# A change to a kernel

A Trainium2 kernel in Tile. Each change is traced through the code before it is run; then its result is given, and at the end why.

## The inputs

From the reference program:

~~~python
kernel_name = 'mk_decoder_postln_d4_seqx_r8_1b4884'
~~~

The reference program's inputs, by name, type and shape:

~~~text
x: float32 [128, 64, 128]
ctx_1024: float32 [128, 64, 128]
mask_BxS2_ik0: int32 [128, 64]
mask_Bx1xSxS2_bk0: bool [128, 1, 64, 64]
L0_attn_gate_w: float32 [128, 8]
L0_attn_gate_b: float32 [8]
L0_attn_w1: float32 [8, 128, 512]
L0_attn_b1: float32 [8, 512]
L0_attn_w2: float32 [8, 512, 128]
L0_attn_b2: float32 [8, 128]
L0_xattn_Wq: float32 [128, 128]
L0_xattn_bq: float32 [128]
L0_xattn_Wk: float32 [128, 128]
L0_xattn_bk: float32 [128]
L0_xattn_Wv: float32 [128, 128]
L0_xattn_bv: float32 [128]
L0_ffn_W1: float32 [512, 128]
L0_ffn_b1: float32 [512]
L0_ffn_W2: float32 [128, 512]
L0_ffn_b2: float32 [128]
L1_attn_Wq: float32 [128, 128]
L1_attn_Wk: float32 [128, 128]
L1_attn_Wv: float32 [128, 128]
L1_attn_Wo: float32 [128, 128]
L1_attn_lambda_q1: float32 [8]
L1_attn_lambda_k1: float32 [8]
L1_attn_lambda_q2: float32 [8]
L1_attn_lambda_k2: float32 [8]
L1_xattn_W_q: float32 [128, 128]
L1_xattn_W_k: float32 [128, 128]
L1_xattn_W_v: float32 [128, 128]
L1_xattn_b_v: float32 [128]
L1_xattn_W_o: float32 [128, 128]
L1_xattn_b_o: float32 [128]
L1_ffn_router_w: float32 [32, 128]
L1_ffn_router_b: float32 [32]
L1_ffn_weights1: float32 [32, 128, 32]
L1_ffn_bias1: float32 [32, 32]
L1_ffn_weights2: float32 [32, 32, 128]
L1_ffn_bias2: float32 [32, 128]
L2_attn_Wq: float32 [128, 128]
L2_attn_Wk: float32 [64, 128]
L2_attn_Wv: float32 [64, 128]
L2_attn_Wo: float32 [128, 128]
L2_attn_bo: float32 [128]
L2_xattn_q_w: float32 [128, 128]
L2_xattn_q_b: float32 [128]
L2_xattn_k_w: float32 [128, 128]
L2_xattn_k_b: float32 [128]
L2_xattn_v_w: float32 [128, 128]
L2_xattn_v_b: float32 [128]
L2_ffn_dw_kernel: float32 [128, 1, 3]
L2_ffn_dw_bias: float32 [128]
L2_ffn_pw_w: float32 [128, 128]
L2_ffn_pw_b: float32 [128]
L2_ffn_router_w: float32 [8, 128]
L2_ffn_router_b: float32 [8]
L2_ffn_expert_w: float32 [8, 128, 128]
L2_ffn_expert_b: float32 [8, 128]
L2_ffn_out_w: float32 [128, 128]
L2_ffn_out_b: float32 [128]
L2_ffn_norm_w: float32 [128]
L2_ffn_ff_down_w: float32 [32, 128]
L2_ffn_ff_down_b: float32 [32]
L2_ffn_ff_up_w: float32 [128, 32]
L2_ffn_ff_up_b: float32 [128]
L3_attn_W_qkva: float32 [384, 128]
L3_attn_gamma: float32 [128]
L3_xattn_Wq: float32 [128, 128]
L3_xattn_bq: float32 [128]
L3_xattn_Wk: float32 [128, 128]
L3_xattn_bk: float32 [128]
L3_xattn_Wv: float32 [128, 128]
L3_xattn_bv: float32 [128]
L3_xattn_Wo: float32 [128, 128]
L3_xattn_bo: float32 [128]
L3_ffn_wg: float32 [128, 8]
L3_ffn_W1: float32 [8, 128, 512]
L3_ffn_b1: float32 [8, 512]
L3_ffn_W2: float32 [8, 512, 128]
L3_ffn_b2: float32 [8, 128]
~~~

## The kernel

This version passes the check below. Parts that the changes do not touch are left out, as marked.

~~~python
import math
from contextlib import ExitStack
import numpy as np
import concourse.bass as bass
import concourse.tile as tile
from concourse import mybir
from concourse.masks import make_identity
from concourse._compat import with_exitstack
F32 = mybir.dt.float32
F16 = mybir.dt.float16
BF16 = mybir.dt.bfloat16
I32 = mybir.dt.int32
# ... lines 13 to 18 left out
P = 128
B, S, D = 128, 64, 128
NTOK = B * S
TPC = 4
CT = TPC * P
BPC = CT // S
NC = NTOK // CT
H, HD = 16, 8
FF, FK = 512, 4
# ... lines 28 to 32 left out
GT = 256
NG = 2 * NTOK // GT + E8 - 1
# ... lines 35 to 42 left out
SPACES = {
    "big": (8 * 512, 3), "qx": (8 * CT // 2, 3), "vx": (BPC * 8 * 34 + 32, 2), "e": (1024, 2),
    "wts": (11 * P, 2), "tab": (1024, 2), "qk": (2 * CT, 2), "w": (BPC * (S + 2), 11), "t": (256, 4),
# ... lines 46 to 50 left out
LAYER_WEIGHTS = ["l0x", "l0f", "l1a", "l1x", "l1f", "l2a", "l2x", "l2f", "l3a", "l3x"]
# ... lines 52 to 55 left out
def _rope_tables():
# ... lines 57 to 62 left out
    sc = (sv[None, :] ** power[:, None]).astype(f32)
    sc = np.concatenate([sc, sc], axis=-1)
    c, s = np.cos(freqs), np.sin(freqs)
    rows = [np.tile(t.T, (H, 1))[_PERM] for t in (c * sc, s * sc, c * (1.0 / sc), s * (1.0 / sc))]
    return np.stack(rows, 1).astype(f32)
def _constants():
# ... lines 69 to 73 left out
    vm2 = (par[:, None] == np.arange(2)[None]).astype(f32)
# ... lines 75 to 77 left out
    group = np.broadcast_to(np.arange(NG), (P, NG)).astype(f32)
    ids = np.arange(NTOK // P)[None, :, None] * P + p[:, None, None] + NTOK * np.arange(2)
    out["small"] = np.concatenate([vm2, rev8, rev32, iota8, group, p[:, None], ids.transpose(0, 2, 1).reshape(P, -1)], 1).astype(f32)
# ... lines 81 to 87 left out
    out["alibi"] = alibi.reshape(S, 16, CT).astype(f16)
    n, i = np.arange(8)[:, None, None], np.arange(2)[None, None, :]
    shift = np.broadcast_to(((i == np.arange(16)[:, None, None, None] // 8) & (n == np.arange(16)[:, None, None, None] % 8))[..., None], (16, 8, 2, 2, 256))
    out["shift"] = (SHIFT_K * shift.reshape(16, 16, CT)).astype(f16)
    out["padq"] = np.full((1, 8 * CT), KEEP_Q, f16)
# ... lines 93 to 106 left out
for _n, _w in (("vm2", 2), ("rev8", 8), ("rev32", 32), ("iota8", 8), ("group", NG), ("part", 1), ("ids", 2 * NTOK // P)):
# ... lines 108 to 123 left out
_WEIGHTS = {
# ... lines 125 to 130 left out
    "l0x": lambda i: [_square(i["L0_xattn_Wq"])],
# ... lines 132 to 135 left out
    "l2a": lambda i: _heads(
        [i["L2_attn_Wq"].T] + [np.repeat(i[f"L2_attn_W{n}"].reshape(8, HD, D), 2, axis=0).reshape(P, D).T for n in "kv"] + [i["L2_attn_Wo"].T]
# ... lines 138 to 148 left out
_NBLOCKS = {"l0x": 1, "l0f": 8, "l1a": 6, "l1x": 2, "l1f": 8, "l2a": 4, "l2x": 1, "l2f": 11, "l3a": 3, "l3x": 2}
_COLS = [
    ("l0xbq", 1, lambda i: i["L0_xattn_bq"][:, None]),
# ... lines 152 to 171 left out
_ROWS = [
    ("l0xbv", lambda i: i["L0_xattn_bv"]),
    ("l0fb2", lambda i: i["L0_ffn_b2"]),
# ... lines 175 to 188 left out
    at, o = {}, 0
    for n, w in names_widths:
        at[n] = (o, o + w)
# ... lines 192 to 212 left out
def tile_decoder(ctx: ExitStack, tc: tile.TileContext, a, out):
    nc = tc.nc
    const = ctx.enter_context(tc.tile_pool(name="const", bufs=1))
    space = ctx.enter_context(tc.tile_pool(name="space", bufs=2))
    sm = ctx.enter_context(tc.tile_pool(name="sm", bufs=2))
    psA = ctx.enter_context(tc.tile_pool(name="psA", bufs=2, space=PSUM))
    psB = ctx.enter_context(tc.tile_pool(name="psB", bufs=4, space=PSUM))
    dram = ctx.enter_context(tc.tile_pool(name="dram", bufs=1, space=DRAM))
    mm = nc.tensor.matmul
    V, A, G = nc.vector, nc.scalar, nc.gpsimd
# ... lines 223 to 229 left out
    def work(tag, shape=(P, 512), name=None, dt=F32):
        tag, name = tag if tag in SPACES else OWN.get(tag, "w"), name or tag
        width, bufs = SPACES[tag]
        t = space.tile([P, width], F32, tag=tag, name=name, bufs=bufs)
        n = math.prod(shape[1:])
        t = t if dt == F32 else t.bitcast(dt)
        t = t[: shape[0], :n]
        if len(shape) > 2:
            ax = "abc"[: len(shape) - 1]
            t = t.rearrange(f"p ({' '.join(ax)}) -> p {' '.join(ax)}", **dict(zip(ax[1:], shape[2:])))
        return t
    X = [const.tile([P, TPC, D], F32, tag=f"x{c}", name=f"x{c}") for c in range(NC)]
    for c in range(NC):
        nc.sync.dma_start(out=X[c], in_=x_in[c])
# ... lines 244 to 258 left out
    def col(n):
        return cols[:, _COL_AT[n][0] : _COL_AT[n][1]]
    def row(n):
        return rows[:, _ROW_AT[n][0] : _ROW_AT[n][1]]
    def sc(n):
        return small[:, _SMALL[n][0] : _SMALL[n][1]]
# ... lines 265 to 268 left out
    def bank(name):
        return psB.tile([P, 512], F32, tag="m", name=name)
    def transposed(src, name, bias=None, scale=None, pad=False):
        ps = bank(f"{name}_ps")
        for t in range(TPC):
            nc.tensor.transpose(ps[:, t * P : (t + 1) * P], src[:, t, :], ident)
        dst = work(name)
        if bias is not None:
            A.activation(dst, ps, AF.Identity, bias=bias)
        elif scale is not None:
            A.activation(dst, ps, AF.Identity, scale=scale)
        else:
            A.copy(dst, ps)
        return dst
# ... lines 283 to 292 left out
    def layernorm(c, r, store=False):
        st = sm.tile([P, TPC, 6], F32, tag="lnst", name="lnst")
        mv = sm.tile([P, TPC, 2], F32, tag="lnmv", name="lnmv")
        for t in range(TPC):
            V.bn_stats(st[:, t, :], r[:, t, :])
        for t in range(TPC):
            V.bn_aggr(mv[:, t, :], st[:, t, :])
# ... lines 300 to 303 left out
        G.tensor_tensor(X[c], r, y[:, :, None].to_broadcast([P, TPC, D]), ALU.mult)
        if store:
            nc.sync.dma_start(out=out_v[c], in_=X[c])
    def with_bias(c, name):
        xb = work("xb", (P, TPC, D))
        G.tensor_tensor(xb, X[c], row(name)[:, None, :].to_broadcast([P, TPC, D]), ALU.add)
        return xb
    def add_norm(c, y, base=None):
        r = work("r", (P, TPC, D))
        V.tensor_tensor(r, y.rearrange("p (t d) -> p t d", t=TPC), X[c] if base is None else base, ALU.add)
        layernorm(c, r)
    def pipelined(items, first, second, before=None):
        st = {}
        last = len(items) - 1
        def slot(n):
            if n == 0 and before:
                before()
            if n <= last:
                st[n] = first(items[n])
            if n:
                second(items[n - 1], st.pop(n - 1))
        return [lambda n=n: slot(n) for n in range(last + 2)]
    def staged(items, *stages):
        def slot(n):
            parts = [stages[k](items[n - k]) for k in range(len(stages)) if 0 <= n - k < len(items)]
            while parts:
                parts = [p for p in parts if next(p, parts) is not parts]
        return [lambda n=n: slot(n) for n in range(len(items) + len(stages) - 1)]
    def spread(items, stage, every):
        active = []
        def slot(n):
            if n % every == 0:
                active.append(stage(items[n // every]))
# ... lines 337 to 342 left out
    def first_of(l, n, revn, shape, name, s=None, oh=None):
        m = sm.tile([*shape, 1], F32, tag=f"fo_m{shape[1]}_{n}", name=f"{name}_m")
        full = [*shape, n]
        V.tensor_reduce(m[:, :, 0], l, AX.X, ALU.max)
# ... lines 347 to 350 left out
        V.tensor_tensor(s, s, sc(revn)[:, None, :].to_broadcast(full), ALU.mult)
        k = sm.tile([*shape, 1], F32, tag=f"fo_k{shape[1]}_{n}", name=f"{name}_k")
        V.tensor_reduce(k[:, :, 0], s, AX.X, ALU.max)
        V.tensor_tensor(oh, s, k.to_broadcast(full), ALU.is_equal)
        return oh, m
    def logits(srcT, w, n, bias, name):
        ps = bank(f"{name}_ps")
# ... lines 358 to 361 left out
        V.tensor_tensor(l, v, bias[:, None, :].to_broadcast([P, TPC, n]), ALU.add)
        return l
    def top2(l, name):
# ... lines 365 to 371 left out
        A.activation(d, d, AF.Tanh, scale=0.5)
# ... lines 373 to 389 left out
    k0_dram = dram.tile([NC, P, CT], F32, tag="k0_dram", name="k0_dram")
    k_dram = dram.tile([NC, 3, 2, P, CT], F16, tag="k_dram", name="k_dram")
# ... lines 392 to 394 left out
    def context(c):
# ... lines 396 to 398 left out
        k = bank("k_ps")
        mm(k, w_ctx[:, 0, :], cT, start=True, stop=True)
        k0 = work("k0")
        A.activation(k0, k, AF.Identity, bias=col("l0xbk"))
        nc.sync.dma_start(out=k0_dram[c], in_=k0)
        t = work("qx", (P, 6, CT), "kk", F16)
        for n, bias in enumerate((None, "l2xbk", "l3xbk")):
            k = bank("k_ps")
            mm(k, w_ctx[:, 1 + n, :], cT, start=True, stop=True)
            split(t[:, 2 * n : 2 * n + 2], 1, k, bias and col(bias))
        nc.sync.dma_start(out=k_dram[c].rearrange("n s p t -> p (n s) t"), in_=t)
        vo = work("vx", (P, TPC, 4 * D), "vo")
        for t in range(TPC):
            v = bank("v_ps")
            mm(v, cT[:, t * P : (t + 1) * P], w_ctx[:, 4:8, :].rearrange("p n d -> p (n d)"), start=True, stop=True)
            (A.copy if t % 2 else V.tensor_copy)(vo[:, t, :], v)
        dst = v_dram[c * CT : (c + 1) * CT].rearrange("(t p) n d -> p t (n d)", p=P)
        nc.sync.dma_start(out=dst, in_=vo)
    NT = NTOK // P
    def tmp(name, shape=(P, NT), dt=F32):
        return sm.tile(list(shape), dt, tag=f"nt_{name}", name=f"nt_{name}", bufs=1)
    def moe_top2():
        buf = dram.tile([NG * GT, XW], F32, tag="moe_x", name="moe_x")
        yt = dram.tile([2 * NTOK, D], F32, tag="moe_y", name="moe_y")
        rows_p = NG * GT // P
# ... lines 424 to 431 left out
        def gate(c, xT):
            ps = bank("lg_ps")
            for t in range(TPC):
                mm(ps[:, t * E8 : (t + 1) * E8], xT[:, t * P : (t + 1) * P], col("gatew"), start=True, stop=True)
            v = ps[:, : TPC * E8].rearrange("p (t e) -> p t e", t=TPC)
            V.tensor_tensor(lg[:, c * TPC : (c + 1) * TPC, :], v, row("gateb")[:, None, :].to_broadcast([P, TPC, E8]), ALU.add)
        for f in pipelined(range(NC), lambda c: transposed(X[c], "xT"), gate):
# ... lines 439 to 442 left out
        wt = tmp("wt", (P, 2, NT))
        d = tmp("d")
        V.tensor_tensor(d, m1[:, :, 0], m2[:, :, 0], ALU.subtract)
        A.activation(wt[:, 0], d, AF.Sigmoid)
        A.activation(wt[:, 1], d, AF.Sigmoid, scale=-1.0)
# ... lines 448 to 450 left out
        inn, tot = bank("in_ps"), bank("tot_ps")
        mm(inn, sq[:, 1, :], ohf, start=True, stop=True)
        mm(tot, sq[:, 2, :], ohf, start=True, stop=True)
        ahead, one = work("ahead", full), tmp("one")
# ... lines 455 to 459 left out
        cnt, last, gi = tmp("cnt", (P, E8)), tmp("last", (P, E8)), tmp("gi", (P, E8), I32)
# ... lines 461 to 469 left out
        slot, si = tmp("slot"), tmp("si", (P, 2, NT), I32)
        for n, o in enumerate((o1, o2)):
            V.tensor_tensor(o, o, ahead, ALU.mult)
            V.tensor_reduce(slot, o, AX.X, ALU.add)
            V.tensor_copy(si[:, n], slot)
        of = tmp("of", (P, NG))
        wi = tmp("wi", (P, NG), dt=I32)
        le = work("big", (P, NG, E8), "le")
        V.tensor_tensor(le, last[:, None, :].to_broadcast([P, NG, E8]), sc("group")[:, :, None].to_broadcast([P, NG, E8]), ALU.is_le)
        V.tensor_reduce(of, le, AX.X, ALU.add)
        V.tensor_scalar(of, of, float(E8 - 1), float(P), ALU.min, ALU.mult)
        V.tensor_scalar(wi, of, sc("part"), None, ALU.add)
        ids = sc("ids").rearrange("p (n t) -> p n t", n=2)
        def send(c):
            for n in range(2):
                x = work(f"send{n}", (P, TPC, XW))
                V.tensor_copy(x[:, :, :D], X[c])
                V.tensor_copy(x[:, :, D], ids[:, n, c * TPC : (c + 1) * TPC])
                for t in range(TPC):
                    k = c * TPC + t
                    scatter(buf, si[:, n, k : k + 1], x[:, t, :], NG * GT, "moe_x")
# ... lines 491 to 502 left out
        def hidden(g):
            x, w = XG.pop(g), W_[g]
            to = sm.tile([P, GT // P], I32, tag="moe_to", name="moe_to", bufs=3)
            V.tensor_copy(to, x[:, :, D])
            ps = bank("xT_ps")
            for j in range(GT // P):
                nc.tensor.transpose(ps[:, j * P : (j + 1) * P], x[:, j, :D], ident)
            xT = work("xT", (P, GT))
            V.tensor_copy(xT, ps[:, :GT])
            hT = work("e", (P, FK, GT), "hT")
            ps = psA.tile([P, FK, GT], F32, tag="s", name="h_ps")
            for k in range(FK):
                mm(ps[:, k, :], w[:, k * P : (k + 1) * P], xT, start=True, stop=True)
            b = FF + FK * D
            for k in range(FK):
                A.activation(hT[:, k, :], ps[:, k, :], AF.Gelu_apprx_tanh, bias=w[:, b + k : b + k + 1])
            return hT, to
        def output(g, state):
            (hT, to), w = state, W_.pop(g)
            y = bank("y")
            for j in range(GT // P):
                for k in range(FK):
                    mm(y[:, j * P : (j + 1) * P], hT[:, k, j * P : (j + 1) * P], w[:, FF + k * D : FF + (k + 1) * D], start=(k == 0), stop=(k == FK - 1))
            yo = work("yo", (P, GT // P, D))
            b2 = w[:, None, EW - D :].to_broadcast([P, GT // P, D])
            V.tensor_tensor(yo, y[:, :GT].rearrange("p (j d) -> p j d", d=D), b2, ALU.add)
            for j in range(GT // P):
                scatter(yt, to[:, j : j + 1], yo[:, j, :], 2 * NTOK, "moe_y")
        def first(g):
            if g == 0:
                for n in range(4):
                    weights(n)
                begin(0)
                begin(1)
            if g + 4 < NG:
                weights(g + 4)
            if g + 2 < NG:
                begin(g + 2)
            return hidden(g)
        def combine(c):
# ... lines 543 to 564 stand in the diff
        t = work(name)
        if bias is None:
            A.copy(t, ps)
        else:
            A.activation(t, ps, AF.Identity, bias=bias)
        return t
# ... lines 571 to 611 stand in the diff
                    mm(
                        y[j * S : (j + 1) * S, f * 256 : (f + 1) * 256],
                        pT[:, f, j * S : (j + 1) * S],
# ... lines 615 to 625 stand in the diff
        for n in range(2):
            src = w[:, 4 * n : 4 * n + 4, :].rearrange("p k m -> p (k m)")
            t = work("tmp", (P, 512), "absw")
            s = sm.tile([P, 1], F32, tag="terns", name="terns")
            A.activation(t, src, AF.Abs)
            V.tensor_reduce(s, t, AX.X, ALU.add)
            ps = bank("tern_ps")
            mm(ps[:, 0:1], sq[:, 2, :], s, start=True, stop=True)
            V.tensor_scalar(s, ps[:, 0:1], 1.0 / (D * FF), 1e-8, ALU.mult, ALU.max)
            V.reciprocal(s, s)
            df = wt[:, n].rearrange("p k m -> p (k m)")
            V.tensor_scalar(df, src, s, None, ALU.mult)
            V.tensor_scalar(df, df, -1.0, 1.0, ALU.max, ALU.min)
            V.tensor_scalar(df, df, 12582912.0, None, ALU.add)
# ... lines 640 to 648 stand in the diff
                for j in range(2):
# ... lines 650 to 664 stand in the diff
    pad_dram = dram.tile([1, NTOK], F16, tag="pad_dram", name="pad_dram")
    def query_tiles():
        for i in range(NBUF):
            q = work("qx", (P, 8, CT), f"QX{i}", F16)
            G.memset(q.bitcast(F32), 0.0)
            QX.append(q)
    def key_tiles():
        KX[:] = [None] * NBUF
    def key_tile(b):
        if KX[b] is None:
            KX[b] = work("big", (P, 16, 2, CT // 2), f"KX{b}", F16)
            V.memset(KX[b].bitcast(F32), 0.0)
            nc.sync.dma_start(out=KX[b][SHIFT:].rearrange("p g i t -> p (g i t)"), in_=a["c_shift"])
    def set_eye(b, which):
        nc.sync.dma_start(out=QX[b][BIAS : BIAS + S], in_=a["c_eye"][which][:, None, :].to_broadcast([S, 8, CT]))
    def set_bias(b, src):
        dst = KX[b][BIAS : BIAS + S].rearrange("p g i t -> p (g i) t")
        if src is None:
            V.memset(KX[b][BIAS : BIAS + S].bitcast(F32), 0.0)
        else:
            nc.sync.dma_start(out=dst, in_=src)
    def value_tiles(diff):
        w = VW[diff]
        tiles = []
        for i in range(2):
            v = work("vx", (P, BPC * 8 * w + 32), f"VX{i}")
            G.memset(v, 0.0)
            vv = v[:, : BPC * 8 * w].rearrange("p (n w) -> p n w", w=w)
            for j in range(2):
                G.memset(vv[j * S : (j + 1) * S, :, w - 2 + j : w - 1 + j], 1.0)
            tiles.append(v)
        return tiles
    def split(t, n, ps, bias=None):
# ... lines 698 to 701 left out
        if bias is None:
            A.copy(hi, ps)
            V.tensor_tensor(lo, ps, hi, ALU.subtract)
        else:
            A.activation(hi, ps, AF.Identity, bias=bias)
            for l, p, h in [(lo[:, g], ps[:, g], hi[:, g]) for g in range(2)] if n else [(lo, ps, hi)]:
                V.scalar_tensor_tensor(l, p, bias, h, ALU.add, ALU.subtract)
    def mha(source, project, wv, finish, diff=False, table=None, before=None, cross=None):
        scale = 1.0 / math.sqrt(HD)
# ... lines 711 to 714 left out
        chunks_done[0] += NC
# ... lines 716 to 719 left out
        def pack(c):
# ... lines 721 to 723 left out
            t = work("qk", (P, parts, CT), "qkhl", F16)
            project(c, src[c], [t[:, n : n + 2] for n in range(0, parts, 2)])
# ... lines 726 to 728 left out
            kv = ks.rearrange("s (r n) t -> (s r) n t", n=8)
            nc.sync.dma_start(out=QX[b][PARTS : PARTS + 32], in_=qv)
            nc.sync.dma_start(out=QX[b][PARTS + 32 : PARTS + 48], in_=qv[0:16])
            for part, at in ((0, 0), (1, 0), (2, 16)):
                for i in range(2):
                    r = PARTS + 16 * part + 8 * i
                    nc.sync.dma_start(
                        out=KX[b][r : r + 8, :, i, :],
                        in_=kv[at + 8 * i : at + 8 * i + 8].rearrange("r n (g t) -> r (n g) t", g=2),
# ... lines 738 to 740 left out
        def values(c):
            if not VX:
                VX.extend(value_tiles(diff))
            x = src.pop(c)[-1]
            vv = VX[c % 2][:, : BPC * 8 * w].rearrange("p (s n w) -> p s n w", s=BPC, n=8)
            if cross is not None:
                t = work("vt", (P, BPC, S))
                for i in range(2):
                    h = slice(i * S, (i + 1) * S)
                    rows_c = v_dram[c * CT : (c + 1) * CT, cross, :].rearrange("(s k) (i d) -> i k s d", s=BPC, i=2)
                    nc.sync.dma_start(out=t[h], in_=rows_c[i])
                for i in range(2):
                    h = slice(i * S, (i + 1) * S)
                    (G.tensor_copy if i else A.copy)(vv[h, :, :, i * dh : (i + 1) * dh], t[h].rearrange("p s (n d) -> p s n d", n=8))
                return
            per = 4 if diff else 8
            for f in range(BPC // per):
                ps = bank("v_ps")
                for s in range(per):
                    for i in range(2):
                        rhs = wv if diff else wv[:, i * S : (i + 1) * S]
                        n = rhs.shape[-1]
                        mm(ps[i * S : (i + 1) * S, s * n : (s + 1) * n], x[:, (per * f + s) * S : (per * f + s + 1) * S], rhs, start=True, stop=True)
                for i in range(2):
                    h = slice(i * S, (i + 1) * S)
                    A.copy(vv[h, per * f : per * f + per, :, i * dh : (i + 1) * dh], ps[h].rearrange("p (s n d) -> p s n d", s=per, n=8))
# ... lines 767 to 770 left out
        def largest(c, t):
# ... lines 772 to 778 left out
            V.tensor_reduce(mx[c][:, t % 2].rearrange("p n i -> p (n i)"), s.rearrange("p n (i k) -> p (n i) k", i=2), AX.X, ALU.max)
        def shift(c, u):
            b = buf(c)
            mh = sm.tile([P, 2, 2, 8], F16, tag="mh", name="mh")
            V.tensor_scalar(mh.rearrange("p t i n -> p t n i"), mx.pop(c), -1.0 / SHIFT_K, None, ALU.mult)
# ... lines 784 to 789 left out
        def weights(c, t):
# ... lines 791 to 796 left out
            A.activation(es[c, t], s, AF.Exp, scale=scale)
        def weighted(c, t):
            e, vv = es.pop((c, t)), VX[c % 2]
# ... lines 800 to 802 left out
            if diff:
                av = bank("av_ps")[:, : 8 * w].rearrange("p (n w) -> p n w", n=8)
# ... lines 805 to 811 left out
            if t % 2 == 0:
                avs[c, t // 2] = bank("av_ps").rearrange("p (g q) -> p g q", g=2)
# ... lines 814 to 817 left out
        def heads(c, u):
            if diff:
                for t in (2 * u, 2 * u + 1):
                    av, r = avs.pop((c, t)), rcs[c][:, t]
# ... lines 822 to 828 left out
            A.copy(av, avs.pop((c, u)))
            ps = bank("o_ps")
# ... lines 831 to 842 left out
        def finishing(c, k):
            if k == 0:
                fin[c] = finish(c, os.pop(c))
# ... lines 846 to 848 left out
        def at(g, f, *args):
            plan.setdefault(g, []).append((f, args))
        nlam = []
        if diff:
            at(-7, lambda: nlam.append(lam_neg()))
        if before:
            at(-7, before)
        for c in range(NC):
# ... lines 857 to 859 left out
            at(g, values, c)
# ... lines 861 to 876 left out
    def out_projected(c, o, wo, bv=None, base=None):
        oT = transposed(o, "oT", bias=bv)
        base = with_bias(c, base) if base else None
        yield
        y = bank("y")
# ... lines 882 to 885 left out
    def lam_neg():
# ... lines 887 to 890 left out
        V.tensor_reduce(s, t, AX.X, ALU.add)
        A.activation(s, s, AF.Exp)
        n = const.tile([P, 1], F32, tag="nlam", name="nlam")
        V.tensor_tensor(n, s[:, 1:2], s[:, 0:1], ALU.subtract)
        V.tensor_scalar(n, n, -LAMBDA_INIT, None, ALU.add)
        return n
    def attn_diff():
        w = W[3]
        ps = bank("rot_ps")
        rot = work("tab", (P, 2, P), "wrot")
        for n in range(2):
            mm(ps[:, n * P : (n + 1) * P], w[:, 4 + n, :], sq[:, 0, :], start=True, stop=True)
        V.tensor_copy(rot, ps[:, : 2 * P].rearrange("p (n m) -> p n m", n=2))
        def project(c, src, t):
            full = [P, BPC, S]
            for n in range(2):
                d = []
                for k, wk in enumerate((w[:, n, :], rot[:, n, :])):
                    ps = bank("rope_ps")
                    mm(ps, wk, src[0], start=True, stop=True)
                    d.append(work("rope", full))
                    V.tensor_tensor(d[k], ps.rearrange("p (b s) -> p b s", b=BPC), rope[:, 2 * n + k, None, :].to_broadcast(full), ALU.mult)
                G.tensor_tensor(d[0], d[0], d[1], ALU.add)
                split(t[n], n, d[0].rearrange("p b s -> p (b s)"))
        def finish(c, o):
            s = work("tmp", (P, TPC, D), "sq")
            V.tensor_tensor(s, o, o, ALU.mult)
            ms = sm.tile([P, TPC * 8], F32, tag="ms32", name="ms32")
            V.tensor_reduce(ms, s.rearrange("p t (h d) -> p (t h) d", h=8), AX.X, ALU.add)
            V.tensor_scalar(ms, ms, 1.0 / 16, 1e-5, ALU.mult, ALU.add)
            yield
            y = rsqrt(ms, TPC * 8, "rms")
            V.tensor_scalar(y, y, 1.0 - LAMBDA_INIT, None, ALU.mult)
            ov = o.rearrange("p t (h d) -> p (t h) d", h=8)
            V.tensor_tensor(ov, ov, y[:, :, None].to_broadcast([P, TPC * 8, 16]), ALU.mult)
            yield
            yield
            yield from out_projected(c, o, w[:, 3, :])
        key_tiles()
        return mha(self_source, project, w[:, 2, :], finish, diff=True)
    def self_source(c):
        return [transposed(X[c], "xT")]
    def projections(w, bq=None, queries=None):
        def project(c, src, t):
            for n, tn in enumerate(t):
                ps = bank("qk"[n] + "_ps")
                mm(ps, w[:, n, :], src[0], start=True, stop=True)
                b = col(bq) if bq else None
                if queries:
                    ps = queries(c, ps)
                split(tn, n, ps, b)
        return project
    def xattn_causal():
        w = W[4]
        def table(c, b):
            if c < NBUF:
                set_eye(b, 0)
                set_bias(b, a["c_causal"][:, None, :].to_broadcast([S, 32, CT // 2]))
        return mha(
            self_source, projections(w), None,
            lambda c, o: out_projected(c, o, w[:, 1, :], bv=col("l1xbv"), base="l1xbo"),
            table=table, cross=1,
        )
    def attn_alibi():
        w = W[6]
        key_tiles()
        def table(c, b):
            if c < NBUF:
                set_eye(b, 1)
                set_bias(b, a["c_alibi"].rearrange("q g (i t) -> q (g i) t", i=2))
        return mha(
            self_source, projections(w), w[:, 2, :],
            lambda c, o: out_projected(c, o, w[:, 3, :], base="l2abo"),
            table=table,
        )
    def xattn_padded():
# ... lines 967 to 970 left out
        ps = psB.tile([P, 1024], F16, tag="m", name="padT_ps")
# ... lines 972 to 975 left out
        def table(c, b):
# ... lines 977 to 979 left out
            for g in range(2):
                src = pad_dram[:, (2 * c + g) * CT // 2 : (2 * c + g + 1) * CT // 2]
                dst = KX[b][BIAS : BIAS + 1].rearrange("p (n g) i t -> p n g (i t)", g=2)[:, :, g]
                for i in range(2):
                    nc.sync.dma_start(out=dst[:, :, i * 256 : i * 256 + 256], in_=src[:, None, :].to_broadcast([1, 8, CT // 2]))
        def finish(c, o):
            r = work("r", (P, TPC, D))
            G.tensor_tensor(r, o, with_bias(c, "l2xbv"), ALU.add)
# ... lines 988 to 990 left out
    def xattn_masked():
# ... lines 992 to 999 left out
        def queries(c, ps):
            live = sm.tile([S, BPC], F16, tag="live", name="live")
            V.tensor_reduce(live, ms[c], AX.X, ALU.max)
            lp = bank("live_ps")
# ... lines 1004 to 1008 left out
            V.scalar_tensor_tensor(q, ps, col("l3xbq"), lv, ALU.add, ALU.mult)
            return q
        def table(c, b):
# ... lines 1012 to 1014 left out
            V.tensor_scalar(f.rearrange("q g (k s) -> q g s k", s=4), ms.pop(c).rearrange("q (g s) k -> q g s k", g=2), 0.0, KEEP_K, ALU.is_equal, ALU.mult)
            for g in range(2):
                dst = KX[b][BIAS : BIAS + S].rearrange("p (n g) i t -> p n g (i t)", g=2)[:, :, g]
                for i in range(2):
                    nc.sync.dma_start(out=dst[:, :, i * 256 : i * 256 + 256], in_=f[:, g, None, :].to_broadcast([S, 8, CT // 2]))
        return mha(
            source, projections(w, queries=queries), None,
            lambda c, o: out_projected(c, o, w[:, 1, :], bv=col("l3xbv"), base="l3xbo"),
            table=table, cross=3,
        )
    def ffn_routed():
# ... lines 1026 to 1032 left out
        b32 = work("tmp", (P, D), "b32")
# ... lines 1034 to 1036 left out
        part = work("tmp", (P, D), "b2_part", BF16)
# ... lines 1038 to 1047 left out
        st = {}
        def route(c):
            xT = transposed(X[c], "xT")
            yield
            l = logits(xT, col("l1fr"), E32, row("l1frb"), "lg32")
# ... lines 1053 to 1060 left out
            o16 = work("qk", (P, 2, CT), "ohT", BF16)
            A.copy(o16[:, 0], ps[:, :CT])
            G.tensor_scalar(o16[:, 1], o16[:, 0], -1.0, None, ALU.add)
            st[c] = [xT, o16]
            yield
        def hidden(c):
            xT, o16 = st[c]
            h = work("h", (P, 2 * FK, CT), "hT8")
            for k in range(0, 8, 2):
                ps = psA.tile([P, 2, 512], F32, tag="s", name="h_ps")
                for j in range(2):
                    mm(ps[:, j, :], sel[:, k + j, :], o16[:, 1], start=True, stop=False)
                    mm(ps[:, j, :], w[:, k + j, :], xT, start=False, stop=True)
                for j in range(2):
                    A.activation(h[:, k + j, :], ps[:, j, :], AF.Relu, bias=col("l1fb1")[:, k + j : k + j + 1])
                yield
            st[c] = [o16, h]
        def output(c):
            o16, h = st.pop(c)
            y = bank("y")
            for t in range(TPC):
                q = slice(t * P, (t + 1) * P)
                mm(y[:, q], o16[:, 0, q], b2, start=True, stop=False)
                for k in range(8):
                    mm(y[:, q], h[:, k, q], w2[:, k, :], start=False, stop=(k == 7))
                yield
            r = work("r", (P, TPC, D))
            rf = r.rearrange("p t d -> p (t d)")
            V.scalar_tensor_tensor(rf, y, 0.0, X[c].rearrange("p t d -> p (t d)"), ALU.max, ALU.add)
            layernorm(c, r)
            yield
        return staged(range(NC), route, hidden, output)
    def ffn_conv():
# ... lines 1094 to 1105 left out
        st, pair = {}, [None]
        def by_tokens(t):
            return t.rearrange("p (t d) -> p t d", t=TPC)
        def convolve(c):
            if c % 2 == 0:
                pair[0] = work("big", (P, 2, 3, CT), "l2f")
            own = [pair[0][:, c % 2, k, :] for k in range(3)]
            ps = bank("xT_ps")
            for t in range(TPC):
                nc.tensor.transpose(ps[:, t * P : (t + 1) * P], X[c][:, t, :], ident)
            xp = work("kT", (P, BPC, S + 2), "xp")
# ... lines 1117 to 1119 left out
            xc = work("qT", (P, BPC, S), "xc")
            A.activation(xc, xp[:, :, 0:S], AF.Identity, bias=col("dwb"), scale=col("dw")[:, 0:1])
            for k in (1, 2):
                V.scalar_tensor_tensor(xc, xp[:, :, k : k + S], col("dw")[:, k : k + 1], xc, ALU.mult, ALU.add)
            yield
            ps = bank("pw_ps")
            mm(ps, w[:, 0, :], xc.rearrange("p b s -> p (b s)"), start=True, stop=True)
            A.activation(own[2], ps, AF.Silu, bias=col("pwb"))
# ... lines 1128 to 1130 left out
            G.tensor_tensor(by_tokens(own[1]), X[c], row("outb")[:, None, :].to_broadcast([P, TPC, D]), ALU.add)
            st[c] = own
            yield
        def route(c):
            own = st[c]
            ps = bank("pwT_ps")
# ... lines 1137 to 1140 left out
            l = logits(own[0], col("l2fr"), E8, row("l2frb"), "lg")
            yield
            own.append(top2(l, "t2"))
            yield
        def experts(c):
            x1T, _, comb, rw = st[c]
# ... lines 1147 to 1164 left out
        def combine(c):
            _, acc, comb, _ = st[c]
            cT = transposed(by_tokens(comb), "combT")
            yield
            z = bank("z")
            for t in range(TPC):
                q = slice(t * P, (t + 1) * P)
                mm(z[:, q], cT[:, q], w[:, 9, :], start=True, stop=True)
            V.tensor_tensor(acc, acc, z, ALU.add)
            s = work("tmp", name="sq")
            A.activation(s, acc, AF.Square)
            yield
            ms = sm.tile([P, TPC], F32, tag="ms4", name="ms4")
            V.tensor_reduce(ms, by_tokens(s), AX.X, ALU.add)
            V.tensor_scalar(ms, ms, 1.0 / D, 1e-6, ALU.mult, ALU.add)
            y = rsqrt(ms, TPC, "rms")
            yield
            for t in range(TPC):
                h = by_tokens(acc)[:, t, :]
                V.scalar_tensor_tensor(h, h, y[:, t : t + 1], row("normw"), ALU.mult, ALU.mult)
            yield
        def end(c):
            h = by_tokens(st.pop(c)[1])
            hT = transposed(h, "oT")
            base = with_bias(c, "upb")
            G.tensor_tensor(base, base, h, ALU.add)
            yield
            ps = bank("dn_ps")
            mm(ps[:32, :], col("downw"), hT, start=True, stop=True)
            g = work("tmp", (32, 512), "g32")
            A.activation(g, ps[:32, :], AF.Gelu, bias=col("downb")[:32])
            yield
            u = bank("u")
# ... lines 1198 to 1202 left out
        return staged(range(NC), convolve, route, experts, combine, end)
    def attn_scan():
        w = W[9]
        st = {}
        def normed(c):
            s = work("tmp", (P, TPC, D), "sq")
            ss = sm.tile([P, TPC], F32, tag="ms4", name="ms4")
            for t in range(TPC):
                A.activation(s[:, t, :], X[c][:, t, :], AF.Square, accum_out=ss[:, t : t + 1])
# ... lines 1212 to 1216 left out
            st[c] = work("o", (P, TPC, D), "xn")
            G.tensor_tensor(st[c], X[c], y[:, :, None].to_broadcast([P, TPC, D]), ALU.mult)
            yield
        def project(c):
            xT = transposed(st.pop(c), "xT", scale=col("gamma"))
            yield
            q = bank("q_ps")
            mm(q, w[:, 0, :], xT, start=True, stop=True)
            ps = psA.tile([P, 2, 512], F32, tag="s", name="kva_ps")
            for k in range(2):
                mm(ps[:, 1 - k, :], w[:, 2 - k, :], xT, start=True, stop=True)
            yield
            g = work("qT", name="gate")
            A.activation(g, ps[:, 1, :], AF.Sigmoid)
            G.memset(g.rearrange("p (b s) -> p b s", b=BPC)[:, :, 0:1], 0.0)
            h = st[c] = work("kT", name="scan")
            V.tensor_tensor_scan(h, g, ps[:, 0, :], 0.0, ALU.mult, ALU.add)
            V.tensor_tensor(h, h, q, ALU.mult)
            yield
        def end(c):
            h = st.pop(c)
            y = bank("y")
# ... lines 1239 to 1243 left out
        return staged(range(NC), normed, project, end)
# ... lines 1245 to 1255 left out
    def ffn_switch():
        taken = {}
        def route(c):
# ... lines 1259 to 1261 left out
            xT = transposed(X[c], "xT")
            ps = bank("lg_ps")
            for t in range(TPC):
                mm(ps[:, t * E8 : (t + 1) * E8], xT[:, t * P : (t + 1) * P], col("wg"), start=True, stop=True)
# ... lines 1266 to 1272 left out
            ps = bank("in_ps")
# ... lines 1274 to 1279 left out
            if c:
                V.tensor_copy(n[:, 0], taken.pop(c - 1)[:, TPC])
# ... lines 1282 to 1289 left out
            V.tensor_reduce(rank, ahead, AX.X, ALU.add)
            V.tensor_tensor(ahead, oh, sc("iota8")[:, None, :].to_broadcast(full), ALU.mult)
            V.tensor_reduce(slot, ahead, AX.X, ALU.add)
# ... lines 1293 to 1297 left out
            V.tensor_reduce(cw, l, AX.X, ALU.add)
            V.reciprocal(cw, cw)
            V.tensor_copy(x[:, :, D], sc("ids")[:, c * TPC : (c + 1) * TPC])
            A.copy(x[:, :, :D], X[c])
# ... lines 1302 to 1304 left out
            layernorm(c, X[c], store=True)
# ... lines 1306 to 1308 left out
        w, st = {}, {}
        def load(eg):
# ... lines 1311 to 1315 left out
            x = st[eg] = work("eb", (RP, n, SW))
            nc.sync.dma_start(out=x, in_=buf[e * RCAP : (e + 1) * RCAP, :].rearrange("(p i) d -> p i d", p=RP)[:, i0 : i0 + n, :])
            yield
        def hidden(eg):
            e, g = eg
            x, n = st[eg], GROUPS[g][1]
            ps = bank("ebT_ps")
            for i in range(n):
                nc.tensor.transpose(ps[:, i * RP : (i + 1) * RP], x[:, i, :D], ident[:RP, :RP])
            xT = work("xT")
            V.tensor_copy(xT[:, : n * RP], ps[:, : n * RP])
            yield
            hT = work("vx", (P, FK, 512), "hT")
            for k in range(0, FK, 2):
                ps = psA.tile([P, 2, 512], F32, tag="s", name="h_ps")
                for j in range(2):
                    mm(ps[:, j, : n * RP], w[e][:, (k + j) * P : (k + j + 1) * P], xT[:, : n * RP], start=True, stop=True)
                for j in range(2):
                    b = FF + FK * D + k + j
                    A.activation(hT[:, k + j, : n * RP], ps[:, j, : n * RP], AF.Gelu, bias=w[e][:, b : b + 1])
                yield
            st[eg] = (x, hT)
        def output(eg):
            e, g = eg
            x, hT = st.pop(eg)
            n = GROUPS[g][1]
            y = bank("y")
            for i in range(n):
                for k in range(FK):
                    mm(y[:RP, i * P : (i + 1) * P], hT[:, k, i * RP : (i + 1) * RP], w[e][:, FF + k * D : FF + (k + 1) * D], start=(k == 0), stop=(k == FK - 1))
                if i % 2:
                    yield
            r = work("r", (RP, n, D))
            V.tensor_tensor(r, y[:RP, : n * P].rearrange("p (i d) -> p i d", i=n), w[e][:RP, None, EW - D :].to_broadcast([RP, n, D]), ALU.add)
            for i in range(n):
                V.scalar_tensor_tensor(r[:, i, :], r[:, i, :], x[:, i, D + 1 : D + 2], x[:, i, :D], ALU.mult, ALU.add)
            yield
            s = sm.tile([P, TPC, 6], F32, tag="lnst", name="lnst")[:RP, :n]
            mv = sm.tile([P, TPC, 2], F32, tag="lnmv", name="lnmv")[:RP, :n]
            for i in range(n):
                V.bn_stats(s[:, i, :], r[:, i, :])
            for i in range(n):
                V.bn_aggr(mv[:, i, :], s[:, i, :])
            v = sm.tile([P, TPC], F32, tag="lnv", name="lnv")
            if n < TPC:
                V.memset(v, 1.0)
            V.tensor_scalar(v[:RP, :n], mv[:, :, 1], LN_EPS, None, ALU.add)
            yv = rsqrt(v, TPC, "ln", RP)[:RP, :n]
            nm = sm.tile([P, TPC], F32, tag="sw_nm", name="sw_nm")[:RP, :n]
            V.scalar_tensor_tensor(nm, mv[:, :, 0], -1.0, yv, ALU.mult, ALU.mult)
            to = sm.tile([P, TPC], I32, tag="sw_to", name="sw_to")[:RP, :n]
            V.tensor_copy(to, x[:, :, D])
            yield
            for i in range(n):
                A.activation(r[:, i, :], r[:, i, :], AF.Identity, scale=yv[:, i : i + 1], bias=nm[:, i : i + 1])
                scatter(out, to[:, i : i + 1], r[:, i, :], NTOK, "out")
# ... lines 1372 to 1378 stand in the diff
    for n, (step, lead) in enumerate(steps):
        while playing and len(playing[-1]) > lead:
            playing = [p for p in playing if p]
            for p in playing:
                p.pop(0)()
        load_weights(n + 1)
        if n == 1:
            query_tiles()
            clear_buffer()
        playing.append(list(step()))
    while any(playing):
        playing = [p for p in playing if p]
        for p in playing:
            p.pop(0)()
def kernel(**inputs):
    import concourse.bacc as bacc
    from concourse.bass_utils import run_bass_kernel_spmd as run
    nc = bacc.Bacc("TRN2", target_bir_lowering=False, num_devices=1)
    arrays = {f"in_{n}_dram": v for n, v in _laid_out(inputs).items()}
    aps = {
        n[3:-5]: nc.dram_tensor(n, v.shape, mybir.dt.from_np(v.dtype), kind="ExternalInput").ap() for n, v in arrays.items()
    }
    out = nc.dram_tensor("out_0_dram", (NTOK, D), F32, kind="ExternalOutput").ap()
    with tile.TileContext(nc, schedule_with_timeline_sim=True) as tc:
        tile_decoder(tc, aps, out)
    r = run(nc, [arrays], core_ids=[0])
    return r.results[0]["out_0_dram"].reshape(B, S, D)
~~~

## The check

Each version is built for the chip and then run in the instruction-level simulator with its race detector on. The run must end, and the outputs must be finite and agree with the reference within bounds. A version can fail by a data race, a semaphore race, a deadlock, NaN or inf, wrong values, a read of memory that it has not written, or a refusal by the build. The simulator fills memory that was never written with NaN and refuses most reads of bytes that still belong to an earlier tile. Tile gives a tile its slot at its first write; tiles of one tag take their slots in the order in which the code first writes them, while other ready work may be reordered; a deadlock over slots is found when the kernel is built.

## Change 1, to the kernel above

~~~diff
--- before.py
+++ after.py
@@ -543,22 +543,24 @@
             y = work("e", (P, 2, TPC, D), "yt")
             for n in range(2):
                 nc.sync.dma_start(out=y[:, n], in_=yt[n * NTOK + c * CT : n * NTOK + (c + 1) * CT, :].rearrange("(t p) d -> p t d", p=P))
+            yield
             for n in range(2):
                 for t in range(TPC):
                     k = c * TPC + t
                     A.activation(y[:, n, t, :], y[:, n, t, :], AF.Copy, scale=wt[:, n, k : k + 1])
+            yield
             r = work("r", (P, TPC, D))
             V.tensor_tensor(r, y[:, 0], y[:, 1], ALU.add)
             V.tensor_tensor(r, r, X[c], ALU.add)
+            yield
             layernorm(c, r)
+            yield
+        combined.append(combine)
         def sending(c):
             context(c)
             send(c)
-        return (
-            [lambda c=c: sending(c) for c in range(NC)]
-            + pipelined(range(NG), first, output)
-            + [lambda c=c: combine(c) for c in range(NC)]
-        )
+        return [lambda c=c: sending(c) for c in range(NC)] + pipelined(range(NG), first, output)
+    combined = []
     def projected(w, srcT, name, bias=None):
         ps = bank(f"{name}_ps")
         mm(ps, w, srcT, start=True, stop=True)
@@ -571,41 +573,53 @@
     def xattn_single():
         w = W[1]
         scale = 1.0 / math.sqrt(D)
-        def scores(c):
-            xT = transposed(X[c], "xT")
-            qT = projected(w[:, 0, :], xT, "qT", col("l0xbq"))
-            kT = work("kT")
-            nc.sync.dma_start(out=kT, in_=k0_dram[c])
-            vz = work("e", (P, 4, 2, D), "vz")
-            v = work("v1", (P, 2, 2, D))
+        st = {}
+        def project(c):
+            kv = work("qx", (P, 4, CT), "l0x")
+            nc.sync.dma_start(out=kv[:, 1], in_=k0_dram[c])
+            v = kv[:, 2].rearrange("p (f j d) -> p f j d", f=2, j=2)
             for i in range(2):
                 src = v_dram[c * CT : (c + 1) * CT, 0, :].rearrange("(f i j k) d -> i f k j d", f=2, i=2, j=2)[i]
                 for f in range(2):
                     nc.sync.dma_start(out=v[i * S : (i + 1) * S, f], in_=src[f])
-            for i in range(2):
-                A.activation(vz[:, :, i, :], v.rearrange("p f j d -> p (f j) d"), AF.Copy, scale=sc("vm2")[:, i : i + 1])
-            xb = with_bias(c, "l0xbv")
+            xT = transposed(X[c], "xT")
+            yield
+            ps = bank("qT_ps")
+            mm(ps, w[:, 0, :], xT, start=True, stop=True)
+            A.activation(kv[:, 0], ps, AF.Identity, bias=col("l0xbq"))
+            st[c] = kv
+            yield
+        def scores(c):
+            qT, kT, v, e = (st[c][:, k] for k in range(4))
             s = psA.tile([P, TPC, S], F32, tag="s", name="s1_ps")
             for p in range(TPC):
                 for j in range(2):
                     b = slice((2 * p + j) * S, (2 * p + j + 1) * S)
                     mm(s[j * S : (j + 1) * S, p, :], qT[:, b], kT[:, b], start=True, stop=True)
+            vz = work("vx", (P, 4, 2, D), "vz")
+            for i in range(2):
+                A.activation(vz[:, :, i, :], v.rearrange("p (n d) -> p n d", n=4), AF.Copy, scale=sc("vm2")[:, i : i + 1])
+            yield
             m = sm.tile([P, TPC, 1], F32, tag="m1", name="m1")
             V.tensor_reduce(m[:, :, 0], s, AX.X, ALU.max)
-            e = work("tmp", (P, TPC, S), "e1")
+            e = e[:, : TPC * S].rearrange("p (t k) -> p t k", t=TPC)
             V.tensor_tensor(e, s, m.to_broadcast([P, TPC, S]), ALU.subtract)
             A.activation(e, e, AF.Exp, scale=scale)
+            yield
             den = sm.tile([P, TPC], F32, tag="den1", name="den1")
             V.tensor_reduce(den, e, AX.X, ALU.add)
             V.reciprocal(den, den)
-            return e, vz, den, xb
-        def values(c, state):
-            e, vz, den, xb = state
+            st[c] = e, vz, den
+            yield
+        def values(c):
+            e, vz, den = st.pop(c)
             ps = bank("p1_ps")
             for f in range(2):
                 nc.tensor.transpose(ps[:, f * P : (f + 1) * P], e[:, 2 * f : 2 * f + 2, :].rearrange("p n k -> p (n k)"), ident)
             pT = work("t1", (P, 2, P), "p1T")
             A.copy(pT, ps[:, : 2 * P].rearrange("p (f q) -> p f q", f=2))
+            xb = with_bias(c, "l0xbv")
+            yield
             y = bank("y")
             for f in range(2):
                 for j in range(2):
@@ -615,11 +629,14 @@
                         vz[:, 2 * f + j].rearrange("p i d -> p (i d)"),
                         start=True, stop=True,
                     )
+            yield
             r = work("r", (P, TPC, D))
             for t in range(TPC):
                 V.scalar_tensor_tensor(r[:, t, :], y[:, t * P : (t + 1) * P], den[:, t : t + 1], xb[:, t, :], ALU.mult, ALU.add)
+            yield
             layernorm(c, r)
-        return pipelined(range(NC), scores, values)
+            yield
+        return staged(range(NC), combined[0], project, scores, values)
     def ffn_ternary():
         w = W[2]
         wt = work("tab", (P, 2, FK, P), "tern")
@@ -640,9 +657,10 @@
             V.tensor_scalar(df, df, 12582912.0, None, ALU.subtract)
             V.tensor_tensor(df, df, src, ALU.subtract)
             V.tensor_tensor(df, df, src, ALU.add)
+        st = {}
         def hidden(c):
             xT = transposed(X[c], "xT")
-            xb = with_bias(c, "l0fb2")
+            yield
             hT = work("h", (P, FK, 512), "hT")
             for k in range(0, FK, 2):
                 ps = psA.tile([P, 2, 512], F32, tag="s", name="h_ps")
@@ -650,15 +668,20 @@
                     mm(ps[:, j, :], wt[:, 0, k + j, :], xT, start=True, stop=True)
                 for j in range(2):
                     A.activation(hT[:, k + j, :], ps[:, j, :], AF.Gelu, bias=col("l0fb1")[:, k + j : k + j + 1])
-            return hT, xb
-        def output(c, state):
-            hT, xb = state
+                yield
+            st[c] = hT
+        def output(c):
+            hT = st.pop(c)
+            xb = with_bias(c, "l0fb2")
             y = bank("y")
             for t in range(TPC):
                 for k in range(FK):
                     mm(y[:, t * P : (t + 1) * P], hT[:, k, t * P : (t + 1) * P], wt[:, 1, k, :], start=(k == 0), stop=(k == FK - 1))
+                if t % 2:
+                    yield
             add_norm(c, y, xb)
-        return pipelined(range(NC), hidden, output)
+            yield
+        return staged(range(NC), hidden, output)
     VW = {False: 2 * HD + 2, True: 4 * HD + 2}
     KX, QX = [], []
     qk_dram = [dram.tile([4, P, CT], F16, tag=f"qk_dram{i}", name=f"qk_dram{i}") for i in range(NBUF)]
@@ -1372,7 +1395,7 @@
             yield
         return spread(range(NC), route, 4) + staged(items, load, hidden, output)
     steps = [
-        (moe_top2, 0), (xattn_single, NC - 1), (ffn_ternary, 1), (attn_diff, 2), (xattn_causal, 17), (ffn_routed, 10),
+        (moe_top2, 0), (xattn_single, 0), (ffn_ternary, 13), (attn_diff, 2), (xattn_causal, 17), (ffn_routed, 10),
         (attn_alibi, 2), (xattn_padded, 18), (ffn_conv, 10), (attn_scan, 1), (xattn_masked, 2), (ffn_switch, 59),
     ]
     playing = []
~~~

### Trace

1. Hunks in order.
 - `combine`: becomes a generator with four `yield`s. It is appended to `combined` and no longer runs in the `moe_top2` list. It touches "e" (`yt`), "r", DRAM `moe_y` and `X[c]`.
 - `xattn_single`: `scores`/`values` become generators `project`, `scores` and `values`. q, k, v and e move into one `work("qx", (P, 4, CT), "l0x")` tile, and `vz` moves from "e" to "vx". The list becomes a four-stage `staged`, with `combined[0]` first.
 - `ffn_ternary`: `hidden` and `output` become generators, and `with_bias` moves into `output`.
 - `steps`: the lead of `xattn_single` goes from NC - 1 = 15 to 0, and that of `ffn_ternary` from 1 to 13.

2. Is `combined[0]` defined when it is read? `combined = []` is executed in the body of `tile_decoder` before the loop over `steps`. `moe_top2()` runs at n=0 and appends to it. `xattn_single()` is called at n=1, after that append. With lead 0, `len(playing[-1]) > 0` keeps popping until the MoE list is empty, so every `scatter` into `yt` is issued before the first `combine`. The DRAM tile `yt` carries the dependency of the reads on the scatters. This closes.

3. Sizes of the new tiles.
 - "qx" is `8 * CT // 2` = 2048 F32 wide, and (4, 512) F32 is exactly 2048.
 - `vz` needs 4·2·128 = 1024 F32. "vx" has 8·8·34 + 32 = 2208.
 - `e[:, : TPC * S]` is 256 of 512 columns.
 - No tag grows, so there is no space question.

4. Who writes the parts of `kv` before they are read? `kv[:, 1]` comes from the DMA of `k0_dram[c]`. `kv[:, 2]` comes from four DMAs (two halves i, two f), covering partitions 0-63 and 64-127 and all 2·2·128 columns. `kv[:, 0]` comes from the activation with `l0xbq`. `kv[:, 3]` is written over 256 columns by the subtract before Exp, the reduction and the transposes read it. Nothing unwritten is read.

5. Stage order in `staged` for `xattn_single`. Slot 0 runs combine(0). Slot 1 runs combine(1) and project(0). Slot 2 adds scores(0), and slot 3 adds values(0). A middle slot 8 runs combine(8), project(7), scores(6), values(5). The last, slot 18, runs values(15). combine(c) writes `X[c]` in `layernorm` a whole slot before `transposed(X[c], "xT")`, so the tracked order is right. A `kv` tile lives from project(c) to the transposes of values(c), over three slots, so about three "qx" tiles are open together in steady state.

6. Which other tiles hold "qx" then? SPACES gives "qx" 3 buffers. Its printed users are `kk` in `context(c)`, `QX{i}` in `query_tiles`, and now `l0x`. `context` runs in the `sending` slots of step 0, and each `kk` ends at its store to `k_dram`, so those slots are released.

7. When is QX first written? The loop has `if n == 1:` followed by `query_tiles()`, before `playing.append(list(step()))` of that same n. At n=1 the step is `xattn_single`. `list(step())` only collects slot closures; none runs until n=2. So the code order is: `G.memset(q.bitcast(F32), 0.0)` for each of the NBUF QX tiles, then the first `l0x` DMA. Tiles of one tag are first written in code order, so QX takes its slots before any `l0x` tile.

8. When are the QX slots released? A release depends on every accessor of the tile. QX is accessed later by `nc.sync.dma_start(out=QX[b][PARTS : PARTS + 32], in_=qv)` in `pack`, and by `set_eye`. Those belong to attention steps from `attn_diff` (n=3) onward. The same QX objects are kept in the list through the later attention steps; no printed line allocates them again.

9. How many slots do they take? The NBUF definition is in the lines left out. The printed evidence is `chunks_done[0] += NC` with NC = 8192/512 = 16. A rotation of 2 would not need a running count, as 16 is a multiple of 2, whereas 16 mod 3 = 1 makes the carried count necessary for a rotation of 3. "qx" has three buffers, as does "big", which carries KX. These fit NBUF = 3, though the value itself is not printed.

10. With NBUF = 3, the first trip runs as follows. QX0, QX1 and QX2 occupy slots 0, 1 and 2. project(0) issues `nc.sync.dma_start(out=kv[:, 1], in_=k0_dram[c])`, the first write of the fourth "qx" tile. It needs one QX tile released. That release needs the QX writes and reads of `attn_diff` and later steps. `attn_diff` projects from `transposed(X[c], "xT")`, and `X[c]` at that point is the result of `ffn_ternary`, which reads the result of values(c), which reads `kv` of c. For c = 0 the chain closes on itself: l0x(0) → release of a QX tile → attention on `X[0]` → values(0) → l0x(0). Reordering ready work cannot break a data cycle.

11. Did the old code avoid this? It used "kT", "qT", "v1", "e" and "tmp" for these operands and wrote no "qx" tile between `query_tiles` and `attn_diff`. The conflict therefore comes from the new `work("qx", ...)` line.

12. If NBUF were 2, one slot would remain. l0x(1) would wait for values(0), which appears two slots later in code, but other ready work may run ahead. The qT banks of waiting chunks would stay held among four "m" banks. That case would be tight, not plainly a cycle, and it is the main uncertainty.

13. "vx" for `vz`: `VX` is made lazily in `values` of `mha`, where `if not VX` guards it, and the `vo` tiles ended in step 0. scores(c) and values(c-1) share a slot, so two `vz` are open with two buffers. The old one is released by matmuls that do not need the new one. No trouble here.

14. PSUM: the score matmuls write rows `j * S` to `j * S + 63` of each column block, with start and stop both set and nothing accumulated. y writes are disjoint column and quadrant regions. The operations themselves are those of the old code. `ffn_ternary` accumulates one t group at a time: its `yield` falls after a finished group (`if t % 2` after the k loop), so no group is interrupted by another in that bank.

15. Lead 13: `xattn_single` has 16 + 4 - 1 = 19 slots. Six are played (slots 0 to 5) before `ffn_ternary` is appended, so values(0) to values(2) are already out. Afterwards the older list pops first in every round, and hidden(n) follows the layernorm of X[n]. `st[c] = hT` is set in slot c after the last `yield`, since `staged` drains every part, and output(c) reads it one slot later.

16. Weighing: the slot cycle on "qx" is met at the first `l0x` tile on every schedule if all three slots are QX, which the rotation count supports. The other places closed. Forecast: the builder finds instructions waiting on each other over "qx" slots.

Verdict before the run: it deadlocks (chance of passing: 10 in 100).

### Result

The version deadlocked.

~~~text
DeadlockException: Deadlock detected!
Tile w_l1a_4957 (needed by I-4958, InstDMACopy from kernel.py::254) is waiting for a slot of tag 'wts' of pool 'space' (bufs=2); all of that tag's slots are held by w_l0f_4399, w_l0x_131.
Tile l0x_4459 (needed by I-4460, InstDMACopy from kernel.py::579) is waiting for a slot of tag 'qx' of pool 'space' (bufs=3); all of that tag's slots are held by QX0_4401, QX1_4403, QX2_4405.
Tile yt_4988 (needed by I-4989, InstDMACopy from kernel.py::545) is waiting for a slot of tag 'e' of pool 'space' (bufs=2); all of that tag's slots are held by yt_4713, yt_4835.
If the tiles on a line above must be live at the same time, raise bufs= for their tag or give some of them another tag.
  line 1425, in kernel: with tile.TileContext(nc, schedule_with_timeline_sim=True) as tc:
~~~

## Why change 1 failed

Another version passed the same check. Against the failing version:

~~~diff
--- before.py
+++ after.py
@@ -949,6 +949,7 @@
             yield
             yield
             yield from out_projected(c, o, w[:, 3, :])
+        query_tiles()
         key_tiles()
         return mha(self_source, project, w[:, 2, :], finish, diff=True)
     def self_source(c):
@@ -1406,7 +1407,6 @@
                 p.pop(0)()
         load_weights(n + 1)
         if n == 1:
-            query_tiles()
             clear_buffer()
         playing.append(list(step()))
     while any(playing):
~~~

The message names the pair of users of tag "qx": `l0x_4459`, from `nc.sync.dma_start(out=kv[:, 1], in_=k0_dram[c])`, waits while `QX0_4401`, `QX1_4403` and `QX2_4405` hold all three slots.

The change put the single-head operands in `work("qx", (P, 4, CT), "l0x")`. In the loop, `query_tiles()` at `n == 1` memsets the QX tiles before any slot of `xattn_single` is played. Tiles of one tag take slots in code order of first write, so QX comes first.

QX is used again in `pack`, from `attn_diff` onward. That step reads `X[c]` after `ffn_ternary`, which reads it after `values(c)`, which needs `l0x`. The cycle closes at the first `l0x`. The waits on "wts" and "e" are likely consequences.

The earlier kernel had the same `query_tiles()` line. Its operands went through `work("kT")`, `work("v1", ...)`, `work("e", ...)` and `work("tmp", ...)`, so no `l0x` followed QX.

The repair drops the call at `n == 1` and puts `query_tiles()` into `attn_diff`. Before that call, lead 2 plays 15 of the 17 `ffn_ternary` slots, and the 13 remaining `xattn_single` slots finish with them. Every `l0x` write then precedes QX, and the cycle is gone: a cure.

On a chip. The build stops while the instructions are being ordered, so no program exists and nothing reaches a chip.

The trace in hindsight. Steps 7, 8 and 10 decided it: QX takes its slots first, keeps them into the attention steps, and `l0x` feeds those steps.

Step 10 says "the first write of the fourth "qx" tile"; sixteen `kk` tiles and three QX tiles precede it, so by the printed lines it is the twentieth in code order. The `kk` slots are free by then, so the conclusion stands.

Step 9 guessed NBUF from `chunks_done`, since its definition is left out; QX0 to QX2 in the message confirm three. That settles step 12's doubt. Step 12 also miscounts: `project(1)` is in slot 2 and `values(0)` in slot 3, so `values(0)` comes one slot after the write of l0x(1), not two. Step 11 also leans on the left-out `OWN` map.

To carry over. When a change moves a short-lived tile onto a tag shared with long-lived tiles, count the slots the long-lived ones hold at its first write, and check whether their last use depends on the new tile. The order of first writes in the code decides who gets the slots.
